# A change to a kernel

A Trainium2 kernel in raw Bass. Each change is traced through the code before it is run; then its result is given, and at the end why.

## The inputs

From the reference program:

~~~python
kernel_name = 'mk_cond_seq_d2_seqx_r4_787b85'
~~~

The reference program's inputs, by name, type and shape:

~~~text
x: float32 [2, 1024, 288]
cond_1152: float32 [2, 288]
L0_cond_W_qkv: float32 [288, 864]
L0_cond_b_qkv: float32 [864]
L0_cond_W_proj: float32 [288, 288]
L0_cond_b_proj: float32 [288]
L0_cond_W_fc1: float32 [288, 1152]
L0_cond_b_fc1: float32 [1152]
L0_cond_W_fc2: float32 [1152, 288]
L0_cond_b_fc2: float32 [288]
L0_cond_W_ada: float32 [288, 1728]
L0_cond_b_ada: float32 [1728]
L1_cond_w_adaln: float32 [288, 1728]
L1_cond_b_adaln: float32 [1728]
L1_cond_w_qkv: float32 [288, 864]
L1_cond_b_qkv: float32 [864]
L1_cond_w_proj: float32 [288, 288]
L1_cond_b_proj: float32 [288]
L1_cond_w_gate: float32 [288, 4]
L1_cond_w1: float32 [4, 288, 1152]
L1_cond_b1: float32 [4, 1152]
L1_cond_w2: float32 [4, 1152, 288]
L1_cond_b2: float32 [4, 288]
~~~

## The kernel

This version passes the check below. Parts that the changes do not touch are left out, as marked.

~~~python
from contextlib import ExitStack
import concourse.bass as bass
from concourse import mybir
ACT = mybir.ActivationFunctionType
ALU = mybir.AluOpType
AX_X = mybir.AxisListType.X
F32 = mybir.dt.float32
F32R = mybir.dt.float32r
BF16 = mybir.dt.bfloat16
ds = bass.ds
P = 128
B, SEQ, C, H = 2, 1024, 288, 16
D = C // H
FF = 4 * C
E = 4
TOKENS = B * SEQ
TILES = TOKENS // P
FULL = C // P
REST = C - FULL * P
KC = FULL + 1
NF = FF // P
BLK = 512
TPB = BLK // P
NBLK = TOKENS // BLK
HALVES = SEQ // BLK
EPS = 1e-6
SCALE = float(D) ** -0.5
HG = 4
GPB = H // HG
GROUPS = B * GPB
KT = SEQ // P
PARTS = ((0, 0), (1, 0), (0, 1))
STACK = len(PARTS) * REST
W_LO = slice(REST, 2 * REST)
H_LO = slice(2 * REST, STACK)
HI, LO, STK = 0, FULL, 2 * FULL
SLOT = 2 * FULL + 1
PASSES = [(k + FULL * wp, k + FULL * hp, P) for k in range(FULL) for wp, hp in PARTS] + [(STK, STK, STACK)]
CX = C + STACK - REST
CHUNK = [(0, P), (P, P), (2 * P, STACK)]
Q_TERMS, K_TERMS = (0, 0, 0, 1, 1, 2), (0, 1, 2, 0, 1, 0)
ROWS = len(Q_TERMS) * D
QK_HEADS = 2 * H
CHUNK_HEADS = P // D
QK_CHUNKS = -(-QK_HEADS // CHUNK_HEADS)
def chunk_rows(c):
    return min(CHUNK_HEADS, QK_HEADS - CHUNK_HEADS * c) * D
def chunk_pieces(c):
    heads = range(CHUNK_HEADS * c, min(CHUNK_HEADS * (c + 1), QK_HEADS))
    out = []
    for n in sorted({h // HG for h in heads}):
        own = [h for h in heads if h // HG == n]
        out.append(((own[0] - heads[0]) * D, len(own) * D, n // GPB, n % GPB, own[0] % HG * D))
    return out
def load_chunks(eng, dst, src, sem):
    for k in range(FULL):
        eng.dma_start(dst(k)[:], src[k * P:(k + 1) * P]).then_inc(sem, 16)
    for n in range(len(PARTS)):
        eng.dma_start(dst(FULL)[n * REST:(n + 1) * REST], src[FULL * P:C]).then_inc(sem, 16)
CHUNK_LOADS = FULL + len(PARTS)
def row(ap, n):
    return ap.rearrange("(o c) -> o c", o=1).broadcast_to([n, ap.shape[0]])
def scopes(nc, ctx, stage):
    def sb(name, shape, dt):
        return ctx.enter_context(nc.sbuf_tensor(f"{stage}_{name}", shape, dt))
    def banks(name, n, width=1):
        shape = [P, 512] if width == 1 else [P, width, 512]
        return [ctx.enter_context(nc.psum_tensor(f"{stage}_{name}{i}", shape, F32)) for i in range(n)]
    sems = []
    @ctx.callback
    def _():
        nc.clear_and_free_semaphores(sems)
        nc.all_engine_barrier()
    def sem(name):
        sems.append(nc.alloc_semaphore(name=f"{stage}_{name}"))
        return sems[-1]
    return sb, banks, sem
CK = C // 3
def modulation(nc, T, x, cond, layers):
    with ExitStack() as ctx:
        sb, banks, sem = scopes(nc, ctx, "ada")
# ... lines 82 to 92 left out
        ps = banks("ada", NA)
        psT = banks("adaT", 1)[0]
        psG = banks("gateP", 2)
# ... lines 96 to 112 left out
        def _(sp):
# ... lines 114 to 117 left out
            for l in range(2):
                sp.dma_start(w[l][:], layers[l].w_ada.rearrange("(k p) n -> p k n", p=CK)).then_inc(w_in[l], 16)
                sp.dma_start(brow[l][:], row(layers[l].b_ada, B)).then_inc(small_in, 16)
                for n, part in enumerate((2, 5)):
                    sp.dma_start(bgate[l][:, n, :], row(layers[l].b_ada[part * C:(part + 1) * C], P)
# ... lines 123 to 126 left out
        def _(pool):
# ... lines 128 to 132 left out
        def _(act):
# ... lines 134 to 136 left out
        def _(dve):
# ... lines 138 to 145 left out
            for l in range(2):
# ... lines 147 to 151 left out
                for n, part in enumerate((0, 1, 3, 4)):
                    c0 = part * C
                    nc.vector.tensor_scalar(acols[l][:, n, 0:FULL * P], arow[l][:, c0:c0 + FULL * P],
                                            float(n % 2), None, ALU.add)
                    tail = arow[l][:, c0 + FULL * P:c0 + C].rearrange("p (o c) -> p o c", o=1)
                    last = nc.vector.tensor_scalar(acols[l][:, n, FULL * P:CX].rearrange("p (o c) -> p o c", c=REST),
# ... lines 158 to 160 left out
                for j, (_, r) in enumerate(CHUNK):
# ... lines 162 to 171 left out
        def _(pe):
# ... lines 173 to 175 left out
            for l in range(2):
# ... lines 177 to 184 left out
                if l:
                    pe.wait_ge(cols_out, 1)
                pe.wait_ge(acols_ready, l + 1)
                for n in range(4):
                    for j, (c0, r) in enumerate(CHUNK):
                        at = (j * 4 + n) * B
                        last = nc.tensor.transpose(psT[0:r, at:at + B], acols[l][:, n, c0:c0 + r], T.ident[0:B, 0:B])
                last.then_inc(cols_ready, 1)
                for g, part in enumerate((2, 5)):
                    for b in range(B):
                        n = 4 * l + 2 * g + b
                        if n >= 2:
                            pe.wait_ge(gate_out, n - 1)
                        for j in range(KC):
                            last = nc.tensor.matmul(psG[n % 2][:, 0:C], screp[:, j, b, :],
                                                    w[l][:, j, part * C:(part + 1) * C],
                                                    start=(j == 0), stop=(j == KC - 1))
                        last.then_inc(gate_ready, 1)
def wait_alone(eng, sem, value, passed):
    eng.wait_ge(sem, value)
    eng.sem_inc(passed, 1)
class Norm:
    def __init__(self, sb, sem):
        self.stats = sb("bn_stats", [P, TPB, 6], F32)
        self.mv = sb("mean_var", [P, TPB, 2], F32)
        self.veps = sb("var_eps", [P, TPB], F32)
        self.std = sb("std", [P, TPB], F32)
        self.rstd = sb("rstd", [P, TPB], F32)
        self.xn = sb("x_normed", [P, TPB, CX], F32)
        self.h = sb("h_mod", [P, KC, BLK], F32)
        self.steps = sem("norm_steps")
        self.passed = sem("waits_passed")
        self.var_ready = sem("var_ready")
        self.std_ready = sem("std_ready")
        self.xn_ready = sem("xn_ready")
        self.xt_ready = sem("xt_ready")
        self.h_ready = sem("h_ready")
        self.hi_ready = sem("hi_ready")
        self.parts_ready = sem("parts_ready")
def norm_variance(nc, dve, N, X, i):
    for t in range(TPB):
        last = nc.vector.bn_stats(N.stats[:, t, :], X[:, ds(i * TPB + t, 1), :].rearrange("p o c -> p (o c)"))
    last.then_inc(N.steps, 1)
    wait_alone(dve, N.steps, i * 3 + 1, N.passed)
    for t in range(TPB):
        last = nc.vector.bn_aggr(N.mv[:, t, :], N.stats[:, t, :])
    last.then_inc(N.steps, 1)
    dve.wait_ge(N.steps, i * 3 + 2)
    nc.vector.tensor_scalar(N.veps[:], N.mv[:, :, 1], EPS, None, ALU.add).then_inc(N.var_ready, 1)
def norm_tiles(nc, dve, N, X, i):
    dve.wait_ge(N.std_ready, i + 1)
    nc.vector.reciprocal(N.rstd[:], N.std[:]).then_inc(N.steps, 1)
    dve.wait_ge(N.steps, i * 3 + 3)
    dve.wait_ge(N.xt_ready, (i + 1) * KC)
    for t in range(TPB):
        x = X[:, ds(i * TPB + t, 1), :]
        again = x[:, :, FULL * P:C].broadcast_to([P, len(PARTS) - 1, REST])
        nc.vector.tensor_scalar(N.xn[:, t, 0:C], x.rearrange("p o c -> p (o c)"),
                                N.mv[:, t, 0:1], N.rstd[:, t:t + 1], ALU.subtract, ALU.mult)
        last = nc.vector.tensor_scalar(N.xn[:, t, C:CX].rearrange("p (o c) -> p o c", c=REST), again,
                                       N.mv[:, t, 0:1], N.rstd[:, t:t + 1], ALU.subtract, ALU.mult)
    last.then_inc(N.xn_ready, 1)
def norm_transposes(nc, pe, N, T, psT, i):
    pe.wait_ge(N.xn_ready, i + 1)
    for j, (c0, r) in enumerate(CHUNK):
        pe.wait_ge(N.h_ready, i * KC + j + 1)
        for t in range(TPB):
            last = nc.tensor.transpose(psT[j][0:r, t * P:(t + 1) * P], N.xn[:, t, c0:c0 + r], T.ident[:])
        last.then_inc(N.xt_ready, 1)
def norm_root(nc, act, N, i):
    act.wait_ge(N.var_ready, i + 1)
    nc.scalar.activation(N.std[:], N.veps[:], ACT.Sqrt).then_inc(N.std_ready, 1)
def norm_modulate(nc, act, N, mod, which, psT, b, i):
    for j, (_, r) in enumerate(CHUNK):
        act.wait_ge(N.xt_ready, (i + 1) * KC + j + 1)
# ... lines 260 to 272 stand in the diff
        hi, lo, part = (HI + j, LO + j, slice(0, P)) if j < FULL else (STK, STK, W_LO)
        nc.vector.tensor_copy(w[0:r, hi, :], f32[0:r, j, :]).then_inc(whi, 1)
        eng.wait_ge(whi, j + 1)
        nc.vector.tensor_tensor(w[part, lo, :], f32[part, j, :], w[part, hi, :].bitcast(F32), ALU.subtract
                                ).then_inc(w_ready, 1)
def over_blocks(eng, body):
    with eng.Fori(0, NBLK - 1) as i:
        body(i, True)
    body(NBLK - 1, False)
def entry(i):
    return slice(i // HALVES, i // HALVES + 1) if isinstance(i, int) else ds(i // HALVES, 1)
def qkv_stage(nc, T, l, W):
    with ExitStack() as ctx:
        sb, banks, sem = scopes(nc, ctx, f"qkv{l}")
        wst = sb("wqkv_f32", [P, KC, 3 * C], F32)
        w = sb("wqkv_parts", [P, SLOT, 3 * C], F32R)
        bqk = sb("b_qk", [CHUNK_HEADS * D, QK_CHUNKS], F32)
        bv = sb("b_v", [P, C], F32)
        N = Norm(sb, sem)
        hT = sb("hT_parts", [P, SLOT, BLK], F32R)
        thirds = [sb(f"thirds{c}", [CHUNK_HEADS * D, 3, BLK], BF16) for c in range(QK_CHUNKS)]
        rest = [sb(f"rest{c}", [CHUNK_HEADS * D, BLK], F32) for c in range(QK_CHUNKS)]
        psT = banks("xT", KC)
        psQ = banks("qk", 2)
        psV = banks("v", 2)
        w_in = sem("w_in")
        b_in = sem("b_in")
        whi_ready = sem("whi_ready")
        w_ready = sem("w_ready")
        v_filled = sem("v_filled")
        qk_ready = sem("qk_ready")
        v_ready = sem("v_ready")
        v_out = sem("v_out")
        first_ready = sem("first_ready")
        rest_ready = sem("rest_ready")
        second_ready = sem("second_ready")
        thirds_ready = sem("thirds_ready")
        stored = [sem(f"stored{c}") for c in range(QK_CHUNKS)]
        pieces = [len(chunk_pieces(c)) for c in range(QK_CHUNKS)]
        block = ctx.enter_context(nc.Block())
        @block.sync
        def _(sp):
            load_chunks(sp, lambda k: wst[:, k, :], W.w_qkv, w_in)
            for c in range(QK_CHUNKS):
                r = chunk_rows(c)
                c0 = c * CHUNK_HEADS * D
                sp.dma_start(bqk[0:r, c:c + 1], W.b_qkv[c0:c0 + r].rearrange("(p o) -> p o", o=1)).then_inc(b_in, 16)
            sp.dma_start(bv[:], row(W.b_qkv[2 * C:3 * C], P)).then_inc(b_in, 16)
            with sp.Fori(0, B) as b:
# ... lines 322 to 328 stand in the diff
                                         ).then_inc(stored[c], 16)
            for c in range(QK_CHUNKS):
                sp.wait_ge(stored[c], 16 * pieces[c] * (NBLK + 1))
        @block.gpsimd
        def _(pool):
            v = T.V[:].rearrange("p g k (j d) -> p (g k j) d", j=HG)
            nc.gpsimd.memset(v[:, :, D:D + 1], 1.0).then_inc(v_filled, 1)
            nc.gpsimd.memset(v[:, :, D + 1:32], 0.0).then_inc(v_filled, 1)
# ... lines 337 to 350 stand in the diff
                    act.wait_ge(rest_ready, i * QK_CHUNKS + c + 1)
                    nc.scalar.activation(thirds[c][0:r, 1, :], rest[c][0:r, :], ACT.Identity
                                         ).then_inc(second_ready, 1)
                for c in range(QK_CHUNKS):
                    r = chunk_rows(c)
                    act.wait_ge(qk_ready, i * QK_CHUNKS + c + 1)
                    act.wait_ge(stored[c], (i + 1) * (16 * pieces[c]))
                    nc.scalar.activation(thirds[c][0:r, 0, :], psQ[c % 2][0:r, :], ACT.Identity,
                                         bias=bqk[0:r, c:c + 1]).then_inc(first_ready, 1)
                    if c:
                        second(c - 1)
                    if c == 1 and more:
                        norm_root(nc, act, N, i + 1)
# ... lines 364 to 369 stand in the diff
            dve.sem_inc(v_out, 2)
            dve.sem_inc(N.parts_ready, KC)
            norm_variance(nc, dve, N, T.X, 0)
            dve.wait_ge(w_in, 16 * CHUNK_LOADS)
            split_weight(nc, dve, w, wst, whi_ready, w_ready)
# ... lines 375 to 400 stand in the diff
                    dst = T.V[:, ds(b * GPB, GPB), ds(half * TPB + t, 1), :].rearrange(
                        "p g o (j d) -> p (g o) j d", j=HG)[:, :, :, 0:D]
                    nc.vector.tensor_tensor(dst, psV[t % 2][:, 0:C].rearrange("p (g j d) -> p g j d", g=GPB, j=HG),
                                            bv[:].rearrange("p (g j d) -> p g j d", g=GPB, j=HG),
                                            ALU.add).then_inc(v_out, 1)
            over_blocks(dve, body)
        @block.tensor
        def _(pe):
            pe.sem_inc(N.xt_ready, KC)
            norm_transposes(nc, pe, N, T, psT, 0)
            pe.wait_ge(w_ready, KC)
            def body(i, more):
                for c in range(QK_CHUNKS):
                    r = chunk_rows(c)
                    c0 = c * CHUNK_HEADS * D
                    if c >= 2:
                        pe.wait_ge(rest_ready, i * QK_CHUNKS + c - 1)
                    for n, (ws, hs, rows) in enumerate(PASSES):
                        if c == 0 and n % len(PARTS) == 0:
                            pe.wait_ge(N.parts_ready, (i + 1) * KC + n // len(PARTS) + 1)
                        last = nc.tensor.matmul(psQ[c % 2][0:r, :], w[0:rows, ws, c0:c0 + r], hT[0:rows, hs, :],
                                                start=(n == 0), stop=(n == len(PASSES) - 1))
                    last.then_inc(qk_ready, 1)
                if more:
                    norm_transposes(nc, pe, N, T, psT, i + 1)
                for t in range(TPB):
                    pe.wait_ge(v_out, i * TPB + t + 1)
                    for n, (ws, hs, rows) in enumerate(PASSES):
                        last = nc.tensor.matmul(psV[t % 2][:, 0:C], hT[0:rows, hs, t * P:(t + 1) * P],
                                                w[0:rows, ws, 2 * C:3 * C], start=(n == 0), stop=(n == len(PASSES) - 1))
                    last.then_inc(v_ready, 1)
                pe.wait_ge(rest_ready, i * QK_CHUNKS + QK_CHUNKS)
            over_blocks(pe, body)
SLOTS = 3
assert HG * HALVES * KT % SLOTS == 1
STEPS = HALVES * KT
ITEMS = HG * KT * 2
PER_STEP = [5, 5, 5, 4, 5, 4, 5, 4, 5, 4, 5, 4, 5, 4, 0, 0]
COPY_STEP, RECIP_STEP, SPREAD_STEP, DIVIDE_STEP = KT + 1, KT + 3, KT + 5, KT + 6
MAX_FIRST = [sum(PER_STEP[:s]) for s in range(STEPS)]
UNIT = 2
TURN_STEP = STEPS - 2
def attention_stage(nc, T, l, W):
    with ExitStack() as ctx:
        sb, banks, sem = scopes(nc, ctx, f"att{l}")
        QS = [sb(f"QS{s}", [P, HG, SEQ], BF16) for s in range(SLOTS)]
        KS = [sb(f"KS{s}", [P, HG, SEQ], BF16) for s in range(SLOTS)]
        VG = [sb(f"VG{s}", [P, KT, HG * 32], F32) for s in range(SLOTS)]
        PR = [sb(f"probs{s}", [P, HG, BLK], F32) for s in range(2)]
        mx = sb("mx", [P, HG * KT, 2], F32)
        negm = sb("neg_max", [P, HG * KT], F32)
        mrow = sb("neg_max_rows", [HG * KT, 2, P], BF16)
        OZ = [sb(f"OZ{s}", [P, BLK], F32) for s in range(HALVES)]
        sums = [sb(f"sums{s}", [P, HG * BLK // P], F32) for s in range(HALVES)]
        inv = [sb(f"inverse{s}", [P, HG * BLK // P], F32) for s in range(HALVES)]
        RR = [sb(f"inverse_rows{s}", [P, BLK], F32) for s in range(HALVES)]
        psS = banks("scores", SLOTS)
        psM = banks("for_max", SLOTS)
        psO = banks("out", HALVES)
        ones_in = sem("ones_in")
        loaded = [sem(f"loaded{s}") for s in range(SLOTS)]
        m_loaded = [sem(f"m_loaded{s}") for s in range(SLOTS)]
        scores_ready = sem("scores_ready")
        exp_done = sem("exp_done")
        pv_done = sem("pv_done")
        row_ready = sem("row_ready")
        row_read = sem("row_read")
        negm_ready = sem("negm_ready")
        mT_ready = sem("mT_ready")
        mhi_ready = sem("mhi_ready")
        mrow_ready = sem("mrow_ready")
        oz_ready = sem("oz_ready")
        rows_zero = sem("rows_zero")
        sums_in = [sem(f"sums_in{s}") for s in range(HALVES)]
        inv_ready = [sem(f"inv_ready{s}") for s in range(HALVES)]
# ... lines 476 to 480 left out
        def over_groups(eng, body):
            body(0, 0, 0)
            with eng.Fori(0, (GROUPS - 2) // SLOTS) as it:
# ... lines 484 to 498 left out
        def _(sp):
            def load(g, s):
                for n, (q, k) in enumerate(zip(Q_TERMS, K_TERMS)):
                    for dst, which, term in ((QS[s], 0, q), (KS[s], 1, k)):
                        src = T.qk_scr[g:g + 1, which, term] if isinstance(g, int) else T.qk_scr[ds(g, 1), which, term]
                        sp.dma_start(dst[n * D:(n + 1) * D, :, :], src.rearrange("o (j d) n -> d (o j) n", j=HG)
                                     ).then_inc(loaded[s], 16)
                src = T.V[:, g] if isinstance(g, int) else T.V[:, ds(g, 1)].rearrange("p o k n -> p (o k) n")
# ... lines 507 to 514 left out
            def turn_sums(g, half):
                rows = slice(D, P, 32)
                sp.wait_ge(oz_ready, g * 2 + half + 1)
                sp.dma_start(sums[half][:], OZ[half][rows, :]).then_inc(sums_in[half], 16)
# ... lines 519 to 521 left out
                sp.dma_start(RR[half][rows, :], inv[half][:]).then_inc(inv_in[half], 16)
# ... lines 523 to 525 left out
            for j in range(HG):
                for g in range(GPB):
                    h = g * HG + j
                    sp.dma_start(T.wp[32 * j:32 * j + D, g, :], W.w_proj[h * D:(h + 1) * D, :]).then_inc(wp_in, 16)
            sp.dma_start(T.wp[D:D + 1, 0, :], row(W.b_proj, 1)).then_inc(wp_in, 16)
# ... lines 531 to 545 left out
        def _(pool):
# ... lines 547 to 549 left out
        def _(act):
            act.sem_inc(exp_done, UNIT * SLOTS)
            def finish(g, half):
                act.wait_ge(pv_done, g * STEPS + (half + 1) * KT + 2)
                act.wait_ge(o_ready, g * 2 + half + 1)
                nc.scalar.activation(OZ[half][:], psO[half][:], ACT.Copy).then_inc(oz_ready, 1)
# ... lines 556 to 569 left out
        def _(dve):
            dve.sem_inc(row_read, SLOTS)
            dve.sem_inc(mrow_ready, 1)
            dve.sem_inc(o_ready, 2)
# ... lines 574 to 580 left out
            def rows_out(g, s, before):
# ... lines 582 to 586 left out
                nc.vector.tensor_tensor(mrow[:, 1, :], max_bank(s, ITEMS)[0:HG * KT, 0:P], mrow[:, 0, :], ALU.subtract
# ... lines 588 to 591 left out
            def divide(g, half):
                dve.wait_ge(z_ready, g * 2 + half + 1)
                dst = T.O[:, g] if isinstance(g, int) else T.O[:, ds(g, 1)].rearrange("p o n -> p (o n)")
                nc.vector.tensor_tensor(dst[:, half * BLK:(half + 1) * BLK], OZ[half][:], psO[half][:], ALU.mult
# ... lines 596 to 600 left out
            def body(g, s, use):
                ns = next_of(s, use)[0]
                for st in range(STEPS):
# ... lines 604 to 610 left out
                    for at, what in ((RECIP_STEP, recip), (DIVIDE_STEP, divide)):
                        if st == at - KT and not is_first(g):
                            what(g - 1, 1)
                        if st == at:
# ... lines 615 to 619 left out
        def _(pe):
            pe.sem_inc(pv_done, 2)
            def max_item(g, s, m):
                j, t, half = m // (2 * KT), m // 2 % KT, m % 2
                pe.wait_ge(row_read, g * ITEMS + m + 1)
                nc.tensor.matmul(max_bank(s, m)[:], QS[s][0:ROWS, j, t * P:(t + 1) * P],
                                 KS[s][0:ROWS, j, half * BLK:(half + 1) * BLK], start=True, stop=True
# ... lines 627 to 630 left out
            def scores(g, s, st, j):
                half, k = divmod(st, KT)
                pe.wait_ge(exp_done, g * (UNIT * HG * STEPS) + UNIT * (HG * st + j + 1))
                nc.tensor.matmul(score_bank(s, st, j)[:], KS[s][0:ROWS + 2, j, k * P:(k + 1) * P],
                                 QS[s][0:ROWS + 2, j, half * BLK:(half + 1) * BLK], start=True, stop=True
# ... lines 636 to 651 left out
            pe.wait_ge(loaded[0], LOADS)
            for m in range(ITEMS):
                max_item(0, 0, m)
            turn(0, 0)
            def body(g, s, use):
                ns, nuse = next_of(s, use)
                pe.wait_ge(m_loaded[s], 32 * (use + 1))
                if not is_last(g):
                    pe.wait_ge(loaded[ns], LOADS * (nuse + 1))
                    pe.wait_ge(mrow_ready, g + 2)
                for st in range(STEPS):
                    items = [] if is_last(g) else list(range(MAX_FIRST[st], MAX_FIRST[st] + PER_STEP[st]))
                    last = (g, s, st - 1) if st else None if is_first(g) else (g - 1, (s - 1) % SLOTS, STEPS - 1)
                    fronts = [[lambda: scores(g, s, st, 0), lambda: scores(g, s, st, 1)],
                              [lambda: scores(g, s, st, 2)], [lambda: last and weigh(*last, range(0, 2))],
                              [lambda: scores(g, s, st, 3), lambda: last and weigh(*last, range(2, HG))]]
                    for n, front in enumerate(fronts):
                        for one in front:
                            one()
                        for m in items[n:n + 1]:
                            max_item(g + 1, ns, m)
                    if st == TURN_STEP and not is_last(g):
                        turn(g + 1, ns)
                    for m in items[len(fronts):]:
                        max_item(g + 1, ns, m)
                    if st == SPREAD_STEP - KT and not is_first(g):
                        spread(g - 1, 1)
                    if st == SPREAD_STEP:
                        spread(g, 0)
            over_groups(pe, body)
            weigh(GROUPS - 1, (GROUPS - 1) % SLOTS, STEPS - 1)
            spread(GROUPS - 1, 1)
class Staging:
    def __init__(self, sb, sem):
        self.w1, self.w2 = sb("w1_f32", [P, FF], F32), sb("w2_f32", [P, NF // KC, C], F32)
        self.w1_in, self.w2_in = sem("w1_in"), sem("w2_in")
        self.w1_split, self.w2_split = sem("w1_split"), sem("w2_split")
        self.hi_ready = sem("w_hi_ready")
def load_expert(sp, S, W, e, n):
    w2 = W.w2[e].rearrange("(f p) n -> p f n", p=P)
    for k in range(KC):
        if n * KC + k:
            sp.wait_ge(S.w1_split, n * KC + k + 1)
        if k < FULL:
            sp.dma_start(S.w1[:], W.w1[e, k * P:(k + 1) * P]).then_inc(S.w1_in, 16)
        else:
            for m in range(len(PARTS)):
                sp.dma_start(S.w1[m * REST:(m + 1) * REST], W.w1[e, FULL * P:C]).then_inc(S.w1_in, 16)
        if n * KC + k:
            sp.wait_ge(S.w2_split, n * KC + k + 1)
        sp.dma_start(S.w2[:], w2[:, 3 * k:3 * k + 3, :]).then_inc(S.w2_in, 16)
def load_biases(sp, W, e, b1, b2, sem):
    sp.dma_start(b1[:], W.b1[e].rearrange("(f p) -> p f", p=P), allow_slow_non_contiguous=True).then_inc(sem, 16)
    sp.dma_start(b2[:], row(W.b2[e], P)).then_inc(sem, 16)
def split_expert(nc, pool, S, w1, w2, n):
    for k, (_, r) in enumerate(CHUNK):
        hi, lo, part = (HI + k, LO + k, slice(0, P)) if k < FULL else (STK, STK, W_LO)
        pool.wait_ge(S.w1_in, 16 * (n * CHUNK_LOADS + (k + 1 if k < FULL else CHUNK_LOADS)))
        nc.gpsimd.tensor_copy(w1[0:r, hi, :], S.w1[0:r]).then_inc(S.hi_ready, 1)
        pool.wait_ge(S.hi_ready, n * 2 * KC + 2 * k + 1)
        nc.gpsimd.tensor_tensor(w1[part, lo, :], S.w1[part], w1[part, hi, :].bitcast(F32), ALU.subtract
                                ).then_inc(S.w1_split, 1)
        if k == FULL:
            pool.wait_ge(S.w1_split, (n + 1) * KC + 1)
        f = slice(3 * k, 3 * k + 3)
        pool.wait_ge(S.w2_in, 16 * (n * KC + k + 1))
        nc.gpsimd.tensor_copy(w2[:, 0, f, :], S.w2[:]).then_inc(S.hi_ready, 1)
        pool.wait_ge(S.hi_ready, n * 2 * KC + 2 * k + 2)
        nc.gpsimd.tensor_tensor(w2[:, 1, f, :], S.w2[:], w2[:, 0, f, :].bitcast(F32), ALU.subtract
                                ).then_inc(S.w2_split, 1)
def project_stage(nc, T, l, W, moe):
    with ExitStack() as ctx:
        sb, banks, sem = scopes(nc, ctx, f"proj{l}")
        upd = sb("update", [P, TPB, C], F32)
# ... lines 726 to 734 stand in the diff
        bias_in = sem("bias_in")
        wg_in = sem("wg_in")
        wg_zero = sem("wg_zero")
        wghi_ready = sem("wghi_ready")
        wg_ready = sem("wg_ready")
        lg_ready = sem("lg_ready")
        lg_copied = sem("lg_copied")
        lgT_ready = sem("lgT_ready")
        lgT_read = sem("lgT_read")
        chain = sem("route_steps")
        ex_ready = sem("ex_ready")
        if moe:
            wgs = sb("w_gate_f32", [P, KC, P], F32)
            wg = sb("w_gate_parts", [P, SLOT, P], F32R)
            lg = sb("logits_sb", [E, BLK], F32)
            LG = sb("logits_all", [P, TILES, E], F32)
            rank = sb("rank", [P, TILES, E], F32)
            cmp = sb("cmp", [P, TILES], F32)
            top = sb("top", [P, TILES], F32)
            ex = sb("ex", [P, TILES, E], F32)
            den = sb("den", [P, TILES], F32)
        def over_inner_blocks(eng, body):
            body(0, False, True)
            with eng.Fori(1, NBLK - 1) as i:
                body(i, True, True)
            body(NBLK - 1, True, False)
        block = ctx.enter_context(nc.Block())
        @block.sync
        def _(sp):
            if moe:
                sp.wait_ge(wg_zero, 1)
                load_chunks(sp, lambda k: wgs[:, k, 0:E], W.w_gate, wg_in)
            load_expert(sp, S, W, 0, 0)
            load_biases(sp, W, 0, T.b1[0], T.b2[0], bias_in)
            sp.wait_ge(bias_in, 32)
        @block.gpsimd
        def _(pool):
            if moe:
                nc.gpsimd.memset(wgs[:], 0.0).then_inc(wg_zero, 1)
            pool.sem_inc(S.w1_split, 1)
            pool.sem_inc(S.w2_split, 1)
            split_expert(nc, pool, S, T.w1[0], T.w2[0], 0)
        @block.scalar
        def _(act):
            act.sem_inc(N.h_ready, KC)
            norm_root(nc, act, N, 0)
            def copy_logits(i):
                act.wait_ge(lg_ready, i + 1)
                nc.scalar.activation(lg[:], psL[0:E, :], ACT.Copy).then_inc(lg_copied, 1)
            def body(i, before, more):
                if more:
                    norm_root(nc, act, N, i + 1)
# ... lines 787 to 792 stand in the diff
                act.wait_ge(chain, 2)
                nc.scalar.activation(ex[:], ex[:], ACT.Exp).then_inc(ex_ready, 1)
        @block.vector
        def _(dve):
            dve.sem_inc(N.parts_ready, KC)
# ... lines 798 to 804 stand in the diff
                x = T.X[:, ds(i * TPB, TPB), :]
                nc.vector.tensor_tensor(x, x, upd[:], ALU.add).then_inc(added, 1)
                wait_alone(dve, added, i + 1, N.passed)
                norm_variance(nc, dve, N, T.X, i)
# ... lines 809 to 815 stand in the diff
                dve.wait_ge(wg_in, 16 * CHUNK_LOADS)
                split_weight(nc, dve, wg, wgs, wghi_ready, wg_ready)
# ... lines 818 to 824 stand in the diff
            if not moe:
                return
            copy_logits(NBLK - 1)
            dve.wait_ge(lgT_read, NBLK)
            n = 0
            def step(ins):
                nonlocal n
                n += 1
                ins.then_inc(chain, 1)
                dve.wait_ge(chain, n)
            step(nc.vector.tensor_reduce(top[:], LG[:], AX_X, ALU.max))
            step(nc.vector.tensor_tensor(ex[:], LG[:], top[:].rearrange("p (t o) -> p t o", o=1).broadcast_to([P, TILES, E]),
                                         ALU.subtract))
            step(nc.vector.memset(rank[:], 0.0))
            for a in range(E):
                for c in range(a + 1, E):
                    step(nc.vector.tensor_tensor(cmp[:], LG[:, :, a], LG[:, :, c], ALU.is_ge))
                    step(nc.vector.tensor_tensor(rank[:, :, c], rank[:, :, c], cmp[:], ALU.add))
                    step(nc.vector.scalar_tensor_tensor(out=rank[:, :, a], in0=rank[:, :, a], scalar=1.0, in1=cmp[:],
                                                        op0=ALU.add, op1=ALU.subtract))
            step(nc.vector.tensor_scalar(rank[:], rank[:], 2.0, None, ALU.is_lt))
            dve.wait_ge(ex_ready, 1)
            step(nc.vector.tensor_tensor(ex[:], ex[:], rank[:], ALU.mult))
            step(nc.vector.reduce_sum(den[:], ex[:], AX_X))
            step(nc.vector.reciprocal(den[:], den[:]))
            step(nc.vector.tensor_tensor(T.cw[:], ex[:], den[:].rearrange("p (t o) -> p t o", o=1).broadcast_to([P, TILES, E]),
                                         ALU.mult))
        @block.tensor
        def _(pe):
            pe.sem_inc(N.xt_ready, KC)
# ... lines 855 to 865 stand in the diff
                pe.wait_ge(N.parts_ready, (i + 2) * KC)
                if i == 0:
                    pe.wait_ge(wg_ready, KC)
                for n, (ws, hs, rows) in enumerate(PASSES):
                    last = nc.tensor.matmul(psL[:], wg[0:rows, ws, :], T.hT[0:rows, hs, i * BLK:(i + 1) * BLK],
                                            start=(n == 0), stop=(n == len(PASSES) - 1))
                last.then_inc(lg_ready, 1)
            def turn_logits(i):
                pe.wait_ge(lg_copied, i + 1)
                if i:
                    pe.wait_ge(lgT_read, i)
                for t in range(TPB):
                    last = nc.tensor.transpose(psLT[:, t * E:(t + 1) * E], lg[:, t * P:(t + 1) * P], T.ident[0:E, 0:E])
                last.then_inc(lgT_ready, 1)
            project(0)
            for i in range(NBLK):
                if i + 1 < NBLK:
                    project(i + 1)
                if moe and i:
                    logits(i - 1)
                norm_transposes(nc, pe, N, T, psT, i)
                if moe and i:
                    turn_logits(i - 1)
            if moe:
                logits(NBLK - 1)
                turn_logits(NBLK - 1)
def mlp_stage(nc, T, l, W, experts):
    with ExitStack() as ctx:
        sb, banks, sem = scopes(nc, ctx, f"mlp{l}")
        SETS = min(2, experts)
        RING = 3
        LAG = 2
        w1, w2, b1, b2 = T.w1, T.w2, T.b1, T.b2
        taken = 0
        def in_O(name, shape, dt):
            nonlocal taken
            n = shape[1] * (shape[2] if len(shape) == 3 else 1)
            ap = T.O[:].rearrange("p g n -> p (g n)")[:, taken:taken + n]
            taken += n
            return ap if len(shape) == 2 else ap.rearrange("p (a b) -> p a b", a=shape[1])
        if experts > 1:
            S = Staging(in_O, sem)
            w1 = [w1[0], sb("w1_parts1", [P, SLOT, FF], F32R)]
            w2 = [w2[0], sb("w2_parts1", [P, 2, NF, C], F32R)]
            b1 = [b1[0], sb("b1_1", [P, NF], F32)]
            b2 = [b2[0], sb("b2_1", [P, C], F32)]
        g32 = [in_O(f"gelu{n}", [P, BLK], F32) for n in range(RING)]
        upd = in_O("update", [P, TPB, C], F32)
        gb2 = in_O("gated_b2", [P, C], F32)
        hp = [sb(f"hidden_parts{n}", [P, 2, BLK], F32R) for n in range(RING)]
        psH = banks("hidden", RING)
        psY = banks("y", TPB)
        passed = sem("waits_passed")
        bias_in = [sem(f"bias_in{s}") for s in range(SETS)]
        bias_used = sem("bias_used")
        h_ready = sem("h_ready")
        gelu_ready = sem("gelu_ready")
        hi_ready = sem("hi_ready")
        parts_ready = sem("parts_ready")
        used = sem("hidden_used")
        y_read = sem("y_read")
        steps = sem("update_steps")
        def over_experts(eng, body):
            if experts == 1:
                body(0, 0, 0)
            else:
                with eng.Fori(0, experts // SETS) as it:
                    for s in range(SETS):
                        body(it * SETS + s, s, it)
        block = ctx.enter_context(nc.Block())
        @block.sync
        def _(sp):
            if experts > 1:
                sp.sem_inc(bias_in[0], 32)
            for e in range(1, experts):
                load_expert(sp, S, W, e, e - 1)
                if e >= SETS:
                    sp.wait_ge(bias_used, e - SETS + 1)
                load_biases(sp, W, e, b1[e % SETS], b2[e % SETS], bias_in[e % SETS])
        @block.gpsimd
        def _(pool):
            if experts > 1:
                pool.sem_inc(S.w1_split, 1)
                pool.sem_inc(S.w2_split, 1)
            for e in range(1, experts):
                if e >= SETS:
                    pool.wait_ge(used, (e - SETS + 1) * NBLK * NF + RING)
                split_expert(nc, pool, S, w1[e % SETS], w2[e % SETS], e - 1)
        @block.scalar
        def _(act):
            def body(e, s, use):
                if experts > 1:
                    act.wait_ge(bias_in[s], (use + 1) * 32)
                with act.Fori(0, NBLK) as i:
                    at = (e * NBLK + i) * NF
                    for f in range(NF):
                        act.wait_ge(h_ready, at + f + 1)
                        act.wait_ge(parts_ready, at + f + 1)
# ... lines 964 to 967 left out
        def _(dve):
            dve.sem_inc(parts_ready, RING)
            dve.sem_inc(y_read, TPB)
            def body(e, s, use):
                if experts > 1:
                    wait_alone(dve, bias_in[s], (use + 1) * 32, passed)
                with dve.Fori(0, NBLK) as i:
                    n = e * NBLK + i
                    gate = T.gate[l][:, 1, entry(i), :].rearrange("p o c -> p (o c)")
                    def weight(t):
                        return 1.0 if experts == 1 else \
                            T.cw[:, ds(i * TPB + t, 1), ds(e, 1)].rearrange("p t e -> p (t e)")
                    for f in range(NF):
                        dve.wait_ge(gelu_ready, n * NF + f + 1)
                        dve.wait_ge(used, n * NF + f + 1)
                        nc.vector.tensor_copy(hp[f % RING][:, 0, :], g32[f % RING][:]).then_inc(hi_ready, 1)
                        dve.wait_ge(hi_ready, n * NF + f + 1)
                        nc.vector.tensor_tensor(hp[f % RING][:, 1, :], g32[f % RING][:],
                                                hp[f % RING][:, 0, :].bitcast(F32), ALU.subtract
                                                ).then_inc(parts_ready, 1)
                        if f == NF // 2:
                            nc.vector.tensor_tensor(gb2[:], gate, b2[s][:], ALU.mult).then_inc(steps, 1)
                            dve.wait_ge(steps, n * 3 + 1)
                            for t in range(TPB):
                                x = T.X[:, ds(i * TPB + t, 1), :].rearrange("p o c -> p (o c)")
# ... lines 993 to 996 left out
                    for t in range(TPB):
                        nc.vector.scalar_tensor_tensor(out=upd[:, t, :], in0=psY[t][:, 0:C], scalar=weight(t), in1=gate,
                                                       op0=ALU.mult, op1=ALU.mult).then_inc(y_read, 1)
                    dve.wait_ge(y_read, n * TPB + 2 * TPB)
                    dve.wait_ge(steps, n * 3 + 2)
                    x = T.X[:, ds(i * TPB, TPB), :]
                    nc.vector.tensor_tensor(x, x, upd[:], ALU.add).then_inc(steps, 1)
                dve.sem_inc(bias_used, 1)
            over_experts(dve, body)
        @block.tensor
        def _(pe):
            pe.sem_inc(used, RING)
            def body(e, s, use):
# ... lines 1010 to 1012 left out
                with pe.Fori(0, NBLK) as i:
                    blk = e * NBLK + i
                    def up(f):
                        pe.wait_ge(parts_ready, blk * NF + f + 1)
                        for n, (ws, hs, rows) in enumerate(PASSES):
                            last = nc.tensor.matmul(psH[f % RING][:], w1[s][0:rows, ws, f * P:(f + 1) * P],
                                                    T.hT[0:rows, hs, ds(i * BLK, BLK)],
                                                    start=(n == 0), stop=(n == len(PASSES) - 1))
                        last.then_inc(h_ready, 1)
                    def down(f):
                        pe.wait_ge(parts_ready, blk * NF + f + 1 + RING)
                        for t in range(TPB):
                            if f == 0:
                                pe.wait_ge(y_read, blk * TPB + t + 1)
# ... lines 1027 to 1038 left out
def store_stage(nc, T, out):
    with ExitStack() as ctx:
        _, _, sem = scopes(nc, ctx, "store")
# ... lines 1042 to 1044 left out
        def _(sp):
# ... lines 1046 to 1060 left out
def program(nc, A, out):
# ... lines 1062 to 1064 left out
    with ExitStack() as ctx:
        sb = lambda name, shape, dt: ctx.enter_context(nc.sbuf_tensor(name, shape, dt))
        T = Shared()
        T.X = sb("X", [P, TILES, C], F32)
        T.ident = sb("ident", [P, P], F32)
        T.mod = [sb(f"mod{l}", [P, 4, KC, B], F32) for l in range(2)]
        T.gate = [sb(f"gate{l}", [P, 2, B, C], F32) for l in range(2)]
        T.cw = sb("expert_weights", [P, TILES, E], F32)
        T.sel = sb("sel", [P, P], F32)
        T.qk_scr = nc.dram_tensor("qk_thirds", (GROUPS, 2, 3, HG * D, SEQ), BF16).ap()
        modulation(nc, T, A["x"], A["cond_1152"], layers)
        selection(nc, T)
        for l, W in enumerate(layers):
            with ExitStack() as layer:
                own = lambda scope, name, shape, dt: scope.enter_context(nc.sbuf_tensor(f"{name}{l}", shape, dt))
                T.O = own(layer, "heads_out", [P, GROUPS, SEQ], F32)
                T.wp = own(layer, "w_proj", [P, GPB, C], F32)
# ... lines 1082 to 1086 left out
                with ExitStack() as scope:
                    T.hT = own(scope, "hT", [P, SLOT, TOKENS], F32R)
# ... lines 1089 to 1093 left out
                    mlp_stage(nc, T, l, W, experts=(1, E)[l])
        store_stage(nc, T, out)
def selection(nc, T):
    with ExitStack() as ctx:
        _, _, sem = scopes(nc, ctx, "sel")
# ... lines 1099 to 1101 left out
        def _(pool):
# ... lines 1103 to 1127 left out
~~~

## The check

Each version is built for the chip and then run in the instruction-level simulator with its race detector on. The run must end, and the outputs must be finite and agree with the reference within bounds. A version can fail by a data race, a semaphore race, a deadlock, NaN or inf, wrong values, a read of memory that it has not written, or a refusal by the build. The simulator fills memory that was never written with NaN and refuses most reads of bytes that still belong to an earlier tile. The race detector takes semaphore waits and drains, with what follows from them, as order. Queue order serves between TensorE's matmuls and transposes, except in the row-tile case below; on another engine it does not order a compute instruction's write after an earlier compute instruction's read, whatever the distance. It also counts as data races, when nothing orders them, two engines on one PSUM bank and 32-partition quadrant, reads included; two matmuls from different row tiles of one tiling mode into one bank and quadrant; and two Pool instructions in which different Q7 cores both read or both write the same 16 partitions, the cores being counted from each operand's start partition. A wait on an engine's compute instruction covers its earlier compute instructions. Most reads of SBUF or PSUM bytes last written under another tensor's name are refused, padding included.

## Change 1, to the kernel above

~~~diff
--- before.py
+++ after.py
@@ -260,13 +260,17 @@
         act.wait_ge(N.parts_ready, i * KC + j + 1)
         nc.scalar.activation(N.h[0:r, j, :], psT[j][0:r, :], ACT.Identity, scale=mod[0:r, which + 1, j, b],
                              bias=mod[0:r, which, j, b]).then_inc(N.h_ready, 1)
-def norm_split(nc, dve, N, hT, i):
+def part_places(j):
+    return ((HI + j, slice(0, P)), (LO + j, slice(0, P))) if j < FULL else ((STK, slice(0, STACK)), (STK, H_LO))
+def norm_high(nc, act, N, hT, i):
     for j, (_, r) in enumerate(CHUNK):
-        dve.wait_ge(N.h_ready, (i + 1) * KC + j + 1)
-        hi, lo, part = (HI + j, LO + j, slice(0, P)) if j < FULL else (STK, STK, H_LO)
-        nc.vector.tensor_copy(hT(hi, slice(0, r)), N.h[0:r, j, :]).then_inc(N.hi_ready, 1)
+        act.wait_ge(N.h_ready, (i + 1) * KC + j + 1)
+        nc.scalar.activation(hT(*part_places(j)[0]), N.h[0:r, j, :], ACT.Copy).then_inc(N.hi_ready, 1)
+def norm_low(nc, dve, N, hT, i):
+    for j in range(KC):
+        (hi, _), (lo, rows) = part_places(j)
         dve.wait_ge(N.hi_ready, i * KC + j + 1)
-        nc.vector.tensor_tensor(hT(lo, part), N.h[part, j, :], hT(hi, part).bitcast(F32), ALU.subtract
+        nc.vector.tensor_tensor(hT(lo, rows), N.h[rows, j, :], hT(hi, rows).bitcast(F32), ALU.subtract
                                 ).then_inc(N.parts_ready, 1)
 def split_weight(nc, eng, w, f32, whi, w_ready):
     for j, (_, r) in enumerate(CHUNK):
@@ -322,7 +326,7 @@
                 with sp.Fori(0, HALVES) as half:
                     i = b * HALVES + half
                     for c in range(QK_CHUNKS):
-                        sp.wait_ge(thirds_ready, i * QK_CHUNKS + c + 1)
+                        sp.wait_ge(thirds_ready, (i + 1) * QK_CHUNKS + c + 1)
                         for r0, r, qk, hg, off in chunk_pieces(c):
                             dst = T.qk_scr[ds(b * GPB + hg, 1), qk, :, off:off + r, ds(half * BLK, BLK)]
                             sp.dma_start(dst.rearrange("o t r n -> r (o t) n"), thirds[c][r0:r0 + r, :, :]
@@ -337,14 +341,23 @@
             nc.gpsimd.memset(T.ones_rows[:], 1.0).then_inc(v_filled, 1)
             nc.gpsimd.memset(T.wp[:], 0.0).then_inc(v_filled, 1)
             pool.wait_ge(v_filled, 4)
+            pool.sem_inc(thirds_ready, QK_CHUNKS)
+            with pool.Fori(0, NBLK) as i:
+                for c in range(QK_CHUNKS):
+                    r = chunk_rows(c)
+                    pool.wait_ge(second_ready, i * QK_CHUNKS + c + 1)
+                    nc.gpsimd.tensor_tensor(thirds[c][0:r, 2, :], rest[c][0:r, :], thirds[c][0:r, 1, :],
+                                            ALU.subtract).then_inc(thirds_ready, 1)
         @block.scalar
         def _(act):
+            hT_at = lambda slot, rows: hT[rows, slot, :]
             act.sem_inc(N.h_ready, KC)
-            act.wait_ge(b_in, 16 * (QK_CHUNKS + 1))
             for c in range(QK_CHUNKS):
                 act.sem_inc(stored[c], 16 * pieces[c])
             norm_root(nc, act, N, 0)
             norm_modulate(nc, act, N, T.mod[l], 0, psT, entry(0), 0)
+            norm_high(nc, act, N, hT_at, 0)
+            act.wait_ge(b_in, 16 * (QK_CHUNKS + 1))
             def body(i, more):
                 def second(c):
                     r = chunk_rows(c)
@@ -364,6 +377,8 @@
                 second(QK_CHUNKS - 1)
                 if more:
                     norm_modulate(nc, act, N, T.mod[l], 0, psT, entry(i + 1), i + 1)
+                    act.wait_ge(v_ready, (i + 1) * TPB)
+                    norm_high(nc, act, N, hT_at, i + 1)
             over_blocks(act, body)
         @block.vector
         def _(dve):
@@ -375,26 +390,19 @@
             norm_tiles(nc, dve, N, T.X, 0)
             dve.wait_ge(b_in, 16 * (QK_CHUNKS + 1))
             def body(i, more):
-                norm_split(nc, dve, N, lambda slot, rows: hT[rows, slot, :], i)
-                def third(c):
-                    r = chunk_rows(c)
-                    dve.wait_ge(second_ready, i * QK_CHUNKS + c + 1)
-                    nc.vector.tensor_tensor(thirds[c][0:r, 2, :], rest[c][0:r, :], thirds[c][0:r, 1, :],
-                                            ALU.subtract).then_inc(thirds_ready, 1)
+                norm_low(nc, dve, N, lambda slot, rows: hT[rows, slot, :], i)
                 for c in range(QK_CHUNKS):
                     r = chunk_rows(c)
                     dve.wait_ge(first_ready, i * QK_CHUNKS + c + 1)
+                    dve.wait_ge(thirds_ready, i * QK_CHUNKS + c + 1)
                     nc.vector.scalar_tensor_tensor(out=rest[c][0:r, :], in0=psQ[c % 2][0:r, :],
                                                    scalar=bqk[0:r, c:c + 1], in1=thirds[c][0:r, 0, :],
                                                    op0=ALU.add, op1=ALU.subtract
                                                    ).then_inc(rest_ready, 1)
-                    if c:
-                        third(c - 1)
                     if more and c == 0:
                         norm_variance(nc, dve, N, T.X, i + 1)
                     if more and c == 2:
                         norm_tiles(nc, dve, N, T.X, i + 1)
-                third(QK_CHUNKS - 1)
                 b, half = (i // HALVES, i % HALVES)
                 for t in range(TPB):
                     dve.wait_ge(v_ready, i * TPB + t + 1)
@@ -726,9 +734,9 @@
         N = Norm(sb, sem)
         S = Staging(sb, sem)
         psT = banks("xT", KC)
-        psP = banks("proj", 2)
+        psP = banks("proj", TPB)
         psL = banks("logits", 1)[0]
-        psLT = banks("logitsT", 1)[0]
+        psLT = psP[0][:, C:C + TPB * E]
         proj_ready = sem("proj_ready")
         gated = sem("gated")
         added = sem("added")
@@ -787,6 +795,7 @@
                 if moe and before:
                     copy_logits(i - 1)
                 norm_modulate(nc, act, N, T.mod[l], 2, psT, entry(i), i)
+                norm_high(nc, act, N, lambda slot, rows: T.hT[rows, slot, ds(i * BLK, BLK)], i)
             over_inner_blocks(act, body)
             if moe:
                 copy_logits(NBLK - 1)
@@ -798,7 +807,7 @@
             def update(i):
                 for t in range(TPB):
                     dve.wait_ge(proj_ready, i * TPB + t + 1)
-                    nc.vector.tensor_tensor(upd[:, t, :], psP[t % 2][:, 0:C],
+                    nc.vector.tensor_tensor(upd[:, t, :], psP[t][:, 0:C],
                                             T.gate[l][:, 0, entry(i), :].rearrange("p o c -> p (o c)"), ALU.mult
                                             ).then_inc(gated, 1)
                 dve.wait_ge(gated, i * TPB + TPB)
@@ -809,7 +818,7 @@
                 norm_tiles(nc, dve, N, T.X, i)
             def copy_logits(i):
                 dve.wait_ge(lgT_ready, i + 1)
-                nc.vector.tensor_copy(LG[:, ds(i * TPB, TPB), :], psLT[:, 0:TPB * E].rearrange("p (t e) -> p t e", e=E)
+                nc.vector.tensor_copy(LG[:, ds(i * TPB, TPB), :], psLT.rearrange("p (t e) -> p t e", e=E)
                                       ).then_inc(lgT_read, 1)
             update(0)
             if moe:
@@ -818,7 +827,7 @@
             def body(i, before, more):
                 if more:
                     update(i + 1)
-                norm_split(nc, dve, N, lambda slot, rows: T.hT[rows, slot, ds(i * BLK, BLK)], i)
+                norm_low(nc, dve, N, lambda slot, rows: T.hT[rows, slot, ds(i * BLK, BLK)], i)
                 if moe and before:
                     copy_logits(i - 1)
             over_inner_blocks(dve, body)
@@ -855,11 +864,11 @@
             def project(i):
                 b, half = divmod(i, HALVES)
                 for t in range(TPB):
-                    if i * TPB + t >= 2:
-                        pe.wait_ge(gated, i * TPB + t - 1)
+                    if i:
+                        pe.wait_ge(gated, (i - 1) * TPB + t + 1)
                     at = half * BLK + t * P
                     for g in range(GPB):
-                        last = nc.tensor.matmul(psP[t % 2][:, 0:C], T.O[:, b * GPB + g, at:at + P], T.wp[:, g, :],
+                        last = nc.tensor.matmul(psP[t][:, 0:C], T.O[:, b * GPB + g, at:at + P], T.wp[:, g, :],
                                                 start=(g == 0), stop=(g == GPB - 1))
                     last.then_inc(proj_ready, 1)
             def logits(i):
~~~

### Trace

1. The hunks, in diff order.
- `norm_split` becomes `norm_high` (ACT writes the hi part of hT, `hi_ready`) and `norm_low` (DVE, `parts_ready`), with `part_places`.
- The SP store waits for `thirds_ready` at `(i + 1) * QK_CHUNKS + c + 1`.
- Pool gains `sem_inc(thirds_ready, QK_CHUNKS)` and a loop computing `thirds[c][.., 2, :]`.
- ACT moves its `b_in` wait later and calls `norm_high`, behind `v_ready` for later blocks.
- DVE loses `third`, gains `wait_ge(thirds_ready, ...)`, and calls `norm_low`.
- In the project stage, `psP` goes from 2 to TPB=4 banks, and `psLT` becomes columns C..C+16 of `psP[0]`.
- ACT gains `norm_high` there.
- `update`, `copy_logits` and `project` use the new banks, and the `gated` waits change.

2. Does the split of hi and lo keep its order? `norm_high` waits `h_ready >= (i+1)*3 + j+1`. ACT pre-increments `h_ready` by 3, so i=0, j=0 needs 4, the first modulate. `norm_low` waits `hi_ready >= i*3 + j+1`, met by ACT alone. For j=2, hi writes rows 0..95 of slot STK, and low then reads and overwrites rows 64..95 on DVE after that wait. `N.h` is rewritten by `norm_modulate(i+1)` only after `parts_ready >= (i+1)*3+j+1`. With 3 pre-incremented, that means `norm_low(i)` part j, which itself followed `norm_high`. Both readers are covered.

3. Is hT in the qkv stage overwritten while PE still reads it? Before `norm_high(i+1)` stands `act.wait_ge(v_ready, (i + 1) * TPB)`. For i=0 that is 4, all V matmuls of block 0. The Trainium skill's tensor-engine page states that matmuls complete in program order, so the earlier Q/K matmuls are done too. DVE's lo write follows via `hi_ready`. PE reads after `parts_ready >= (i+1)*3 + n//3 + 1`, so 4, 5, 6 for block 0. Ordered.

4. Pool's `third`. QK_CHUNKS is ceil(32/7)=5. Pool waits `second_ready >= i*5+c+1`; ACT's second reads `rest[c]` and writes term 1 before that. Does DVE overwrite `rest[c]` early? It waits `thirds_ready >= i*5+c+1`: for i=0 at most 5, the pre-increment; for i=1, c=0 it needs 6, Pool's chunk 0 of block 0. The last trip, i=3, c=4, needs 20, which is 5 plus 15 trips, the last being block 2's chunk 4. The SP wait for i=0, c=0 is 6, Pool's first result.

5. Does Pool's write to term 2 overtake the previous store of `thirds[c]`? ACT's first waits `stored[c]`, then `first_ready`, `rest_ready`, second and `second_ready` lead to Pool, so the old store is finished. Operands are SBUF only, fp32 and bf16, legal on Pool; each core works on its own partitions and reads nothing Pool wrote just before. Closed.

6. Does the qkv stage deadlock? For i=0, ACT's `norm_root(1)` at c=1 needs DVE's variance, issued after chunk 0. `norm_modulate(1)` needs PE's transposes, placed before the V matmuls. The new `v_ready` wait needs DVE's V adds, which precede DVE's `norm_low(1)`. `b_in` moved to before the first activation biased by `bqk` and depends on SP loads only. No cycle appears.

7. Project stage banks: psT 3 + psP 4 + psL 1 = 8 banks, which fits. `psP[t]` reuse: `project(i)` for i>0 waits `gated >= (i-1)*4+t+1`, the update that read bank t in block i-1. Sound for the projection columns alone.

8. Now `psLT = psP[0][:, C:C + TPB * E]`, columns 288..303 of the same 2 KiB bank as projection t=0. Accesses by PE are project t=0 and `turn_logits`; by DVE, `update` t=0 and `copy_logits`. Question one: does `turn_logits(0)` collide with `update(2)`'s read? PE at i=1 issues project(2), logits(0), norm_transposes(1), turn_logits(0). The last waits `lg_copied >= 1`, from ACT's `copy_logits(0)` in body(1). That follows `norm_root(2)`, which waits `var_ready >= 3`. That variance follows DVE's `wait_ge(gated, i * TPB + TPB)` in update(2). So update(2)'s reads of `psP[0]` are finished. This direction holds.

9. Question two: does the next projection collide with `copy_logits`? DVE body(1) runs update(2), norm_low(1), copy_logits(0). `copy_logits(0)` waits `lgT_ready >= 1`, which the last transpose of turn_logits(0) posts, then reads `psLT` in bank `psP[0]`. PE's next work after turn_logits(0) is i=2: project(3). Its t=0 wait is `gated >= (3-1)*4+0+1 = 9`. Count 9 is update(2), t=0, which step 8 showed already passed before turn_logits(0) could run. The wait falls through at once and PE issues matmuls with output `psP[0][:, 0:C]`.

10. Does any other wait stand between? PE's waits on `lgT_read` are in `turn_logits`, `if i: pe.wait_ge(lgT_read, i)`; the first is in turn_logits(1), after project(3). In project(3) only `gated` is waited on, and the values 9..12 all come from update(2), before `copy_logits(0)` on DVE. Nothing makes PE wait for DVE's read. Both accesses become ready on the same event, the end of turn_logits(0).

11. Do disjoint columns excuse it? They are 0..287 against 288..303, but one bank and all four quadrants. The Trainium skill's PSUM page says TensorE writing while VectorE reads one bank and quadrant is a collision even at disjoint columns, and that guarding goes by bank and quadrant. The check counts it as a data race. Values would not be erased: `start` clears bits, not data, and `copy_logits` reads data only.

12. Remaining places. The old kernel gave `psLT` its own bank, so the late `lgT_read` wait sufficed there; the merge removed that separation. For i=3 no projection follows, so the missing order arises once, at project(3) in layer 1, where `moe` makes logits run. In the project stage, each block's `T.hT` columns are written once by ACT, then DVE, and read after `parts_ready >= (i+2)*3`: fine. Does ACT block? `norm_root(i+1)` needs update(i+1)'s variance, issued before DVE waits for transposes(i), so progress continues.

13. Weighing: the split, the Pool loop and the waits close. The one fault is the unordered pair of project(3) t=0 writing bank `psP[0]` and DVE's `copy_logits(0)` reading it, released by the same event with no semaphore from read to write. It is present on every schedule. No earlier build refusal or hang was found, so the forecast is a data race through a PSUM bank conflict.

Verdict before the run: it fails with a data race (chance of passing: 4 in 100).

### Result

The version failed with a data race.

~~~text
PsumBankConflict: PSUM bank conflict (core 0): DVE READ(proj1_proj0) and the earlier PE WRITE(proj1_proj0) both use PSUM bank 3, partitions 0-31, and nothing orders them: the earlier instruction is PE instruction #4675 and engine DVE is only synchronized with PE instructions through #4671.
Prior Instruction I-14672 :  PE Matmult out=[dt.float32@proj1_proj0_set:[[512, 128], [1, 288]]] in=[dt.float32@w_proj1_set+864:[[1152, 128], [1, 288]], dt.float32@heads_out1_set+7680:[[8192, 128], [1, 128]]] start_tensor_calc=False stop_tensor_calc=True tile_size=(128, 128) tile_position=(0, 0)  update:S[proj1_proj_ready]++1
Current Instruction I-14486 : DVE TensorCopy out=[dt.float32@proj1_logits_all_set:R[DVE_tmp_14495][[64, 128], [1, 16]]] in=[dt.float32@proj1_proj0_set+288:[[512, 128], [1, 16]]]  update:S[proj1_lgT_read]++1
~~~

## Trying a fix

Steps 9 and 10 found it: offset 7680 = 7 * 1024 + 512 makes PE #4675 project(3)'s last t=0 matmul, four past #4671, the last transpose; DVE's TensorCopy is `copy_logits(0)`. PE must await `lgT_read` before project(3), the only projection after a logits turn.

~~~diff
--- before.py
+++ after.py
@@ -890,4 +890,6 @@
             for i in range(NBLK):
                 if i + 1 < NBLK:
+                    if moe and i >= 2:
+                        pe.wait_ge(lgT_read, i - 1)
                     project(i + 1)
                 if moe and i:
~~~

At i=2 PE now waits for `lgT_read >= 1`, posted by the read itself. A cycle is the risk: `copy_logits(0)` needs only turn_logits(0), issued earlier on PE, and precedes update(3) on DVE. The next `lgT_read` increment needs turn_logits(1), after the wait, so the count is ordered. Layer 0 skips the wait, and turn_logits(1) still follows update(3) through `var_ready` and `lg_copied`. A hidden later fault is possible but unlikely. Chance of passing: 92 in 100.

The patched version passed the check.

The pass confirms that one wait on `lgT_read` before `project(3)` closes the pair without a deadlock; the patched version was not run on a chip. It cures the fault and keeps the merged bank. It gives up an overlap: all four tiles of `project(3)` now wait for `copy_logits(0)`, which in DVE's queue stands behind `norm_low(1)`, though only t=0 shares the bank. The try's claim that `copy_logits(0)` needs only `turn_logits(0)` leaves out that place in the queue. No cycle follows: `norm_low(1)` needs `norm_high(1)`, which is fed by `norm_transposes(1)`, and PE issues those before `turn_logits(0)`. That layer 0 skips the wait rests on a left-out call.

## Why change 1 failed

The deciding rule is in the check's list of data races and on the Trainium skill's PSUM page: PSUM is guarded by bank and 32-partition quadrant, and disjoint columns do not excuse two engines.

Before the change `psLT` had a bank of its own, whose only writer was `turn_logits`, so a wait on `lgT_read` there was early enough.

A chip is exposed too: the page reports `PSUM_COLLISION`, with colliding reads returning wrong data. Whether the two accesses overlap in time there was not run.

The trace in hindsight. The cause was reached. Steps 9 and 10 decided it, and step 11 rightly refused the disjoint columns as an excuse.

Recounts agree on banks 3 + 4 + 1 = 8, `parts_ready` 4, 5, 6, `thirds_ready` 20 on the last trip and `var_ready` 3. One claim is too strong: steps 10 and 13 let the end of `turn_logits(0)` release both accesses, but in DVE's queue `copy_logits(0)` also stands behind `norm_low(1)`, which waits for ACT's `norm_high(1)`. The missing order, and so the verdict, does not depend on it.

Step 12 places the pair at `project(3)` in layer 1 only: the message names that pair, and the pass with this one wait bears out that the check meets no other. The failing run stopped there, but the patched version keeps the Pool loop and `norm_high`/`norm_low` and passes, so the conclusions of steps 2 to 6 are settled for the check.

To carry over. When two PSUM tiles are merged into one bank, test each access to either tile against each access to the other from another engine, reads included, by bank and quadrant: a wait that protected the old tile's reuse may come after the first new writer.
